# Layer-2 column attention: four-slot probability buffer with a later reuse wait, and a two-step arithmetic adjacency mask on GpSimd

A Trainium2 kernel in raw Bass, reviewed for correctness before it was run.

## The reference

~~~python
import numpy as np
import jax
import jax.numpy as jnp
def _softmax(x, axis=-1):
    return jax.nn.softmax(x, axis=axis)
def _gelu(x):
    return jax.nn.gelu(x, approximate=True)
def _silu(x):
    return jax.nn.silu(x)
def _sigmoid(x):
    return jax.nn.sigmoid(x)
def _layernorm(x, axis=-1, eps=1e-05):
    m = jnp.mean(x, axis=axis, keepdims=True)
    v = jnp.var(x, axis=axis, keepdims=True)
    return (x - m) / jnp.sqrt(v + eps)
def _scatter_add(tgt, idx, src, axis=0):
    return tgt.at[idx].add(src)
def _segment_sum(src, seg, n):
    return jax.ops.segment_sum(src, seg, n)
kernel_name = 'mk_adj_resnorm_d4_adj_r2_48a199'
def setup_inputs(seed: int=0):
    np.random.seed(seed)
    _w = jnp.asarray
    def _rec_inputs():
        import jax
        import jax.numpy as jnp
        _gk = jax.random.key(seed)
        x = -0.003407 + 1.001 * jax.random.normal(jax.random.fold_in(_gk, 1), (8, 1024, 64), jnp.float32)
        _w = (1.0 + jnp.arange(1024, dtype=jnp.float32)) ** (-0.5)
        _w = _w / _w.mean()
        _pij = jnp.clip(0.0078125 * _w[:, None] * _w[None, :], 0.0, 1.0)
        _a = jax.random.uniform(jax.random.fold_in(_gk, 2), (8, 1024, 1024)) < _pij
        adj = _a.astype(jnp.int32)
        return (x, adj)
    x, adj = _rec_inputs()
    def _L0_gnn_setup():
        import jax, jax.numpy as jnp
        import numpy as np
        NEG_INF = -1e+22
        key = jax.random.key(seed)
        k1, k2, k3, k4 = jax.random.split(key, 4)
        B, T, C, O = (2, 512, 64, 64)
        feat = jax.random.normal(k1, (B, T, C), dtype=jnp.float32)
        adj = jax.random.randint(k2, (B, T, T), 0, 2, dtype=jnp.int32)
        W1 = jax.random.normal(k3, (O, 2 * C), dtype=jnp.float32) * (2 * C) ** (-0.5)
        W2 = jax.random.normal(k4, (O,), dtype=jnp.float32) * O ** (-0.5)
        return {'feat': feat, 'adj': adj, 'W1': W1, 'W2': W2}
    _L0_gnn_all = _L0_gnn_setup()
    _L0_gnn_in = {k: v for k, v in _L0_gnn_all.items() if k in ('W1', 'W2')}
    del _L0_gnn_all
    def _L1_gnn_setup():
        import jax, jax.numpy as jnp
        import numpy as np
        SLOPE = 0.2
        def act(x):
            return jax.nn.leaky_relu(x, negative_slope=SLOPE)
        def _xavier(k, shape):
            fan_in, fan_out = (shape[0], shape[1])
            lim = float(np.sqrt(6.0 / (fan_in + fan_out)))
            return jax.random.uniform(k, shape, jnp.float32, -lim, lim)
        key = jax.random.key(seed)
        ks = jax.random.split(key, 8)
        B, N, C = (2, 512, 64)
        edge_attr = jax.random.normal(ks[0], (B, N, C), jnp.float32)
        edge_adj = jax.random.randint(ks[1], (B, N, N), 0, 2).astype(jnp.int32)
        U2 = _xavier(ks[2], (C, C))
        W2 = _xavier(ks[3], (C, C))
        yita = _xavier(ks[4], (C, 1))
        beta = _xavier(ks[5], (1, 1))
        linW = _xavier(ks[6], (C, C))
        linb = jax.random.uniform(ks[7], (C,), jnp.float32, -0.1, 0.1)
        return dict(edge_attr=edge_attr, edge_adj=edge_adj, e_max=1, U2=U2, W2=W2, yita=yita, beta=beta, linW=linW, linb=linb)
    _L1_gnn_all = _L1_gnn_setup()
    _L1_gnn_in = {k: v for k, v in _L1_gnn_all.items() if k in ('U2', 'W2', 'yita', 'beta', 'linW', 'linb')}
    del _L1_gnn_all
    def _L2_gnn_setup():
        import jax, jax.numpy as jnp
        import numpy as np
        NEG_BIG = -9000000000000000.0
        key = jax.random.key(seed)
        ks = jax.random.split(key, 6)
        B, N, C, F = (4, 2048, 64, 64)
        x = jax.random.normal(ks[0], (B, N, C), dtype=jnp.float32)
        adj = jax.random.randint(ks[1], (B, N, N), 0, 2, dtype=jnp.int32)
        W1 = jax.random.normal(ks[2], (C, F), dtype=jnp.float32) * (1.0 / np.sqrt(C))
        b1 = jnp.zeros((F,), dtype=jnp.float32)
        a1 = jax.random.normal(ks[3], (F,), dtype=jnp.float32) * (1.0 / np.sqrt(F))
        ba1 = jnp.zeros((1,), dtype=jnp.float32)
        a2 = jax.random.normal(ks[4], (F,), dtype=jnp.float32) * (1.0 / np.sqrt(F))
        ba2 = jnp.zeros((1,), dtype=jnp.float32)
        return {'x': x, 'adj': adj, 'W1': W1, 'b1': b1, 'a1': a1, 'ba1': ba1, 'a2': a2, 'ba2': ba2}
    _L2_gnn_all = _L2_gnn_setup()
    _L2_gnn_in = {k: v for k, v in _L2_gnn_all.items() if k in ('W1', 'b1', 'a1', 'ba1', 'a2', 'ba2')}
    del _L2_gnn_all
    def _L3_gnn_setup():
        import jax, jax.numpy as jnp
        import numpy as np
        B, M, D, H, NBT = (128, 128, 64, 8, 5)
        NEG_SLOPE = 0.2
        key = jax.random.key(seed)
        ks = jax.random.split(key, 10)
        s = 1.0 / np.sqrt(D)
        sp = 1.0 / np.sqrt(D * H)
        return {'atom_embeddings': jax.random.normal(ks[0], (B, M, D), dtype=jnp.float32), 'edges': jax.random.randint(ks[1], (B, M, M), 0, NBT, dtype=jnp.int32), 'Wq': jax.random.normal(ks[2], (D, D * H), dtype=jnp.float32) * s, 'bq': jnp.zeros((D * H,), dtype=jnp.float32), 'Wk': jax.random.normal(ks[3], (D, D * H), dtype=jnp.float32) * s, 'bk': jnp.zeros((D * H,), dtype=jnp.float32), 'Wv': jax.random.normal(ks[4], (D, D * H), dtype=jnp.float32) * s, 'bv': jnp.zeros((D * H,), dtype=jnp.float32), 'edge_bias': jax.random.normal(ks[5], (NBT, H), dtype=jnp.float32) * 0.1, 'Wp': jax.random.normal(ks[6], (D * H, D), dtype=jnp.float32) * sp, 'bp': jnp.zeros((D,), dtype=jnp.float32)}
    _L3_gnn_all = _L3_gnn_setup()
    _L3_gnn_in = {k: v for k, v in _L3_gnn_all.items() if k in ('Wq', 'bq', 'Wk', 'bk', 'Wv', 'bv', 'edge_bias', 'Wp', 'bp')}
    del _L3_gnn_all
    return {'x': x, 'adj': adj, 'L0_gnn_W1': _L0_gnn_in['W1'], 'L0_gnn_W2': _L0_gnn_in['W2'], 'L1_gnn_U2': _L1_gnn_in['U2'], 'L1_gnn_W2': _L1_gnn_in['W2'], 'L1_gnn_yita': _L1_gnn_in['yita'], 'L1_gnn_beta': _L1_gnn_in['beta'], 'L1_gnn_linW': _L1_gnn_in['linW'], 'L1_gnn_linb': _L1_gnn_in['linb'], 'L2_gnn_W1': _L2_gnn_in['W1'], 'L2_gnn_b1': _L2_gnn_in['b1'], 'L2_gnn_a1': _L2_gnn_in['a1'], 'L2_gnn_ba1': _L2_gnn_in['ba1'], 'L2_gnn_a2': _L2_gnn_in['a2'], 'L2_gnn_ba2': _L2_gnn_in['ba2'], 'L3_gnn_Wq': _L3_gnn_in['Wq'], 'L3_gnn_bq': _L3_gnn_in['bq'], 'L3_gnn_Wk': _L3_gnn_in['Wk'], 'L3_gnn_bk': _L3_gnn_in['bk'], 'L3_gnn_Wv': _L3_gnn_in['Wv'], 'L3_gnn_bv': _L3_gnn_in['bv'], 'L3_gnn_edge_bias': _L3_gnn_in['edge_bias'], 'L3_gnn_Wp': _L3_gnn_in['Wp'], 'L3_gnn_bp': _L3_gnn_in['bp']}
def reference(x, adj, L0_gnn_W1, L0_gnn_W2, L1_gnn_U2, L1_gnn_W2, L1_gnn_yita, L1_gnn_beta, L1_gnn_linW, L1_gnn_linb, L2_gnn_W1, L2_gnn_b1, L2_gnn_a1, L2_gnn_ba1, L2_gnn_a2, L2_gnn_ba2, L3_gnn_Wq, L3_gnn_bq, L3_gnn_Wk, L3_gnn_bk, L3_gnn_Wv, L3_gnn_bv, L3_gnn_edge_bias, L3_gnn_Wp, L3_gnn_bp):
    import jax
    import jax.numpy as jnp
    def _L0_gnn_ref(feat, adj, W1, W2):
        import jax, jax.numpy as jnp
        import numpy as np
        NEG_INF = -1e+22
        C = feat.shape[-1]
        W1a, W1b = (W1[:, :C], W1[:, C:])
        fa = jnp.einsum('btc,oc->bto', feat, W1a)
        fb = jnp.einsum('btc,oc->bto', feat, W1b)
        h = jax.nn.relu(fa[:, :, None, :] + fb[:, None, :, :])
        att = jnp.einsum('bijo,o->bij', h, W2)
        mask = jnp.where(adj > 0, 0.0, NEG_INF).astype(att.dtype)
        att = jax.nn.softmax(att + mask, axis=-1)
        return jnp.einsum('bij,bjc->bic', att, feat)
    def _L1_gnn_ref(edge_attr, edge_adj, e_max, U2, W2, yita, beta, linW, linb):
        import jax, jax.numpy as jnp
        import numpy as np
        SLOPE = 0.2
        def act(x):
            return jax.nn.leaky_relu(x, negative_slope=SLOPE)
        def _xavier(k, shape):
            fan_in, fan_out = (shape[0], shape[1])
            lim = float(np.sqrt(6.0 / (fan_in + fan_out)))
            return jax.random.uniform(k, shape, jnp.float32, -lim, lim)
        vu = edge_attr @ U2
        iv = edge_attr @ W2
        lr = act(vu[:, :, None, :] + iv[:, None, :, :])
        scores = jnp.einsum('bijc,c->bij', lr, yita[:, 0])
        scores = jnp.where(edge_adj > 0, scores, jnp.float32(-1000000000000.0))
        alpha = jax.nn.softmax(scores, axis=2)
        agg = act(jnp.einsum('bij,bjc->bic', alpha, edge_attr))
        emb = act((agg + (1.0 + beta[0, 0]) * edge_attr) @ linW.T + linb)
        return emb
    def _L2_gnn_ref(x, adj, W1, b1, a1, ba1, a2, ba2):
        import jax, jax.numpy as jnp
        import numpy as np
        NEG_BIG = -9000000000000000.0
        seq_fts = jnp.einsum('bnc,cf->bnf', x, W1) + b1
        f1 = seq_fts @ a1 + ba1[0]
        f2 = seq_fts @ a2 + ba2[0]
        logits = f1[:, None, :] + f2[:, :, None]
        logits = jax.nn.leaky_relu(logits, negative_slope=0.01)
        attention = jnp.where(adj > 0, logits, jnp.float32(NEG_BIG))
        coefs = jax.nn.softmax(attention, axis=1)
        ret = jnp.einsum('bij,bjf->bif', coefs, seq_fts)
        return jax.nn.elu(ret)
    def _L3_gnn_ref(atom_embeddings, edges, Wq, bq, Wk, bk, Wv, bv, edge_bias, Wp, bp):
        import jax, jax.numpy as jnp
        import numpy as np
        B, M, D, H, NBT = (128, 128, 64, 8, 5)
        NEG_SLOPE = 0.2
        b, m, d = atom_embeddings.shape
        h = edge_bias.shape[1]
        q = (atom_embeddings @ Wq + bq).reshape(b, m, h, d)
        k = (atom_embeddings @ Wk + bk).reshape(b, m, h, d)
        v = (atom_embeddings @ Wv + bv).reshape(b, m, h, d)
        scale = 1.0 / jnp.sqrt(jnp.asarray(d, dtype=q.dtype))
        scores = jnp.einsum('bmhd,bnhd->bhmn', q, k) * scale
        scores = scores + jnp.transpose(edge_bias[edges], (0, 3, 1, 2))
        scores = jax.nn.leaky_relu(scores, NEG_SLOPE)
        mask = (edges > 0)[:, None, :, :]
        scores = jnp.where(mask, scores, jnp.asarray(-1000000000.0, dtype=scores.dtype))
        attn = jax.nn.softmax(scores, axis=-1)
        out = jnp.einsum('bhmn,bnhd->bmhd', attn, v).reshape(b, m, h * d)
        return out @ Wp + bp
    x = _layernorm(x + _L0_gnn_ref(x, adj, L0_gnn_W1, L0_gnn_W2), axis=-1)
    x = _layernorm(x + _L1_gnn_ref(x, adj, 1, L1_gnn_U2, L1_gnn_W2, L1_gnn_yita, L1_gnn_beta, L1_gnn_linW, L1_gnn_linb), axis=-1)
    x = _layernorm(x + _L2_gnn_ref(x, adj, L2_gnn_W1, L2_gnn_b1, L2_gnn_a1, L2_gnn_ba1, L2_gnn_a2, L2_gnn_ba2), axis=-1)
    x = _layernorm(x + _L3_gnn_ref(x, adj, L3_gnn_Wq, L3_gnn_bq, L3_gnn_Wk, L3_gnn_bk, L3_gnn_Wv, L3_gnn_bv, L3_gnn_edge_bias, L3_gnn_Wp, L3_gnn_bp), axis=-1)
    return x
_drawn_inputs = setup_inputs
def setup_inputs(seed=0):
    import zlib
    import numpy as np
    out = dict(_drawn_inputs(seed))
    spreads = {'L2_gnn_b1': (0.0, 0.1),
     'L3_gnn_bq': (0.0, 0.324),
     'L3_gnn_bk': (0.0, 0.783),
     'L3_gnn_bv': (0.0, 0.1),
     'L3_gnn_bp': (0.0, 0.1)}
    factors = {'L3_gnn_edge_bias': 3.896}
    for name, (base, spread) in spreads.items():
        noise = np.random.default_rng([zlib.crc32(name.encode()), seed]).standard_normal(out[name].shape)
        drawn = base * np.exp(spread * noise) if base else spread * noise
        out[name] = jnp.asarray(drawn.astype(out[name].dtype))
    for name, factor in factors.items():
        out[name] = (out[name] * factor).astype(out[name].dtype)
    return out
~~~

## The kernel before

This version passed the check below.

Parts that the change does not touch are left out, as marked.

~~~python
import numpy as np
from contextlib import ExitStack
import concourse.bass as bass
from concourse import mybir
F32 = mybir.dt.float32
BF16 = mybir.dt.bfloat16
I32 = mybir.dt.int32
ALU = mybir.AluOpType
ACT = mybir.ActivationFunctionType
P = 128
C = 64
HALF = 512
NEG = -1.0e30
LOWEST = -3.0e38
EPS = 1e-5
GAT_SLOPE = 0.2
L2_SLOPE = 0.01
GROUPS = 16
SLOTS = 4
def act_share(g):
    return (3,) if g % 2 == 0 else (2, 3)
ACT_PER_TILE = sum(len(act_share(g)) for g in range(GROUPS))
DVE_PER_TILE = 4 * GROUPS - ACT_PER_TILE
# ... lines 24 to 27 left out
def project_nodes(nc, src, dst, lin, w_a, w_b, w_t, X, B2, A2, TB, work, ident, nb, n):
# ... lines 29 to 31 left out
    with ExitStack() as ctx:
        sem = lambda s: ctx.enter_context(nc.semaphore(s))
        pX = ctx.enter_context(nc.psum_tensor(f"{lin}pX", [C, n], F32))
        pB = ctx.enter_context(nc.psum_tensor(f"{lin}pB", [P, n], F32))
        pA = ctx.enter_context(nc.psum_tensor(f"{lin}pA", [P, n // 2], F32))
        pT = ctx.enter_context(nc.psum_tensor(f"{lin}pT", [P, n], F32))
# ... lines 38 to 91 left out
def additive_attention(nc, name, adj, X, XN, B2, A2, TB, w_sel, hidden, adj_in, mask, Z, PT, small, ident,
                       lin, nb, n):
    tiles = n // P
    T = nb * tiles
    rows = n // 2
    with ExitStack() as ctx:
        sem = lambda s: ctx.enter_context(nc.semaphore(name + s))
        psS = [ctx.enter_context(nc.psum_tensor(f"{name}psS{i}", [P, n], F32)) for i in range(2)]
        psT = ctx.enter_context(nc.psum_tensor(f"{name}psT", [P, n], F32))
        psO = ctx.enter_context(nc.psum_tensor(f"{name}psO", [P, HALF], F32))
        psU = ctx.enter_context(nc.psum_tensor(f"{name}psU", [P, HALF], F32))
# ... lines 103 to 120 left out
        def _(sp):
            def load(k, slot):
                sp.dma_start(adj_in[:, slot, :], adj[bass.ds(k * P, P), :]).then_inc(adj_loaded[slot], 16)
            load(0, 0)
            load(1, 1)
# ... lines 126 to 130 left out
        def _(gp):
            def make_mask(k, m, slot, first):
# ... lines 133 to 136 left out
                gp.tensor_scalar(mask[:, slot, :], adj_in[:, slot, :], 0.0, NEG,
                                 ALU.is_le, ALU.mult).then_inc(mask_raw, 1)
                if TB is not None:
                    gp.wait_ge(mask_raw, k + 1)
                    gp.tensor_tensor(mask[:, slot, :], mask[:, slot, :],
                                     TB[:, bass.ds((k // tiles) * n, n)], ALU.add).then_inc(mask_ready, 1)
            def inverse_deviation(k):
                gp.wait_ge(var_ready, k + 1)
                gp.nop(nofuse=True)
                gp.tensor_scalar(vare, mv[:, 1:2], EPS, 1.0, ALU.add, ALU.mult).then_inc(eps_added, 1)
                gp.wait_ge(eps_added, k + 1)
                gp.tensor_tensor(rstd, vare, halfc, ALU.pow).then_inc(rstd_ready, 1)
# ... lines 149 to 157 left out
        def _(act):
            def hidden_units(k, first):
                made = 0
                for g in range(GROUPS):
                    for q in act_share(g):
# ... lines 163 to 165 left out
                        act.activation(hidden[:, g % SLOTS, q, :], B2[:, bass.ds((k // tiles) * n, n)], ACT.Relu,
                                       bias=A2[:, bass.ds(pair, 1)]).then_inc(hid_act, 1)
                        made += 1
                    yield g
            def exponentials(k):
                act.wait_ge(max_ready, k + 1)
                act.activation(Z[:, :], Z[:, :], ACT.Exp, bias=negm, accum_out=den).then_inc(probs_ready, 1)
            def copy_turned(k):
                act.wait_ge(probs_turned, k + 1)
                act.wait_ge(agg_ready, k)
                act.activation(PT[:, 0:HALF], psT[:, 0:HALF], ACT.Copy).then_inc(turned_act, 1)
            def copy_u(k):
                act.wait_ge(u_turned, k + 1)
# ... lines 179 to 194 left out
        def _(dve):
            steps = 3 if lin is None else 7
            def hidden_units(k, first):
                for g in range(GROUPS):
                    if not (first and g < SLOTS):
                        dve.wait_ge(hid_used, k * GROUPS + g - SLOTS + 1)
                    for q in range(4):
# ... lines 202 to 204 left out
                        dve.tensor_scalar(hidden[:, g % SLOTS, q, :], B2[:, bass.ds((k // tiles) * n, n)],
                                          A2[:, bass.ds(pair, 1)], 0.0, ALU.add, ALU.max).then_inc(hid_dve, 1)
                    yield g
            def masked_max(k, par):
                dve.wait_ge(hid_used, (k + 1) * GROUPS)
                dve.wait_ge(mask_ready, k + 1)
                dve.wait_ge(probs_turned, k)
                dve.nop(nofuse=True)
                dve.tensor_tensor_reduce(out=Z[:, :], in0=psS[par][:, :], in1=mask[:, par, :], scale=1.0,
                                         scalar=LOWEST, op0=ALU.add, op1=ALU.max, accum_out=mx).then_inc(mask_used, 1)
                dve.wait_ge(mask_used, k + 1)
                dve.wait_ge(probs_ready, k)
                dve.tensor_scalar(negm, mx, -1.0, None, ALU.mult).then_inc(max_ready, 1)
            def copy_turned(k, par):
                dve.wait_ge(probs_turned, k + 1)
                dve.tensor_copy(PT[:, HALF:n], psT[:, HALF:n]).then_inc(turned_dve, 1)
            def step(k, i, ins):
                ins.then_inc(dve_step, 1)
                dve.wait_ge(dve_step, k * steps + i + 1)
            def norm_in(k, i):
                step(k, i, dve.bn_stats(stats, y))
                dve.nop(nofuse=True)
                dve.bn_aggr(mv, stats).then_inc(var_ready, 1)
            def layer_norm(k, par):
                dve.wait_ge(rstd_ready, k + 1)
                dve.tensor_scalar(XN[:, bass.ds(k * C, C)], y, mv[:, 0:1], rstd,
                                  ALU.subtract, ALU.mult).then_inc(x_written, 1)
            def weighted_plain(k, par):
                dve.wait_ge(agg_ready, k + 1)
                dve.wait_ge(x_written, k)
# ... lines 235 to 237 left out
                norm_in(k, 2)
            def weighted_lin(k, par):
                dve.wait_ge(agg_ready, k + 1)
                step(k, 0, dve.reciprocal(rden, den))
# ... lines 242 to 244 left out
                dve.scalar_tensor_tensor(out=agg, in0=xt(k), scalar=lin["beta1"], in1=agg,
                                         op0=ALU.mult, op1=ALU.add).then_inc(u_ready, 1)
            def after_lin(k, par):
                dve.wait_ge(lin_ready, k + 1)
                dve.wait_ge(x_written, k)
# ... lines 250 to 256 left out
            else:
                posts = {3: masked_max, 8: copy_turned, 11: weighted_lin, 14: after_lin, 15: layer_norm}
            def tile(k, first, post, par):
                for g in hidden_units(k, first):
                    if post and g in posts:
# ... lines 262 to 270 left out
        def _(pe):
# ... lines 272 to 297 left out
            if lin is not None:
                posts[9] = turn_u
                posts[11] = linear
            def tile(k, par, first, post):
                if not first:
                    pe.wait_ge(mask_used, k - 1)
# ... lines 304 to 322 left out
HEADS = 8
PAIRS = HEADS // 2
EDGE_TYPES = 5
def multi_head_attention(nc, adj, out, w, X, buf, ident, nb, n):
    tiles = n // P
    STEPS = tiles * HEADS
    BODY = 2 * HEADS
    UNITS = STEPS // 2
# ... lines 331 to 339 left out
    with ExitStack() as ctx:
        sem = lambda s: ctx.enter_context(nc.semaphore("m3" + s))
        psS = [ctx.enter_context(nc.psum_tensor(f"m3S{i}", [P, n], F32)) for i in range(2)]
        psT = ctx.enter_context(nc.psum_tensor("m3T", [P, n], F32))
        psO = ctx.enter_context(nc.psum_tensor("m3O", [P, HALF], F32))
        psQ = ctx.enter_context(nc.psum_tensor("m3Q", [P, PAIRS, P], F32))
# ... lines 346 to 404 left out
        def _(gp):
            for signal in (mask_ready, bias_ready, eps_added, rstd_ready):
                gp.sem_inc(signal, 1)
            with gp.Fori(0, nb) as b:
                def make_mask(d, s):
# ... lines 410 to 412 left out
                    gp.nop(nofuse=True)
                    gp.tensor_scalar(maskf[:, :], adj_in[:, t, :], 0.0, NEG, ALU.is_le, ALU.mult).then_inc(mask_ready, 1)
                    gp.wait_ge(mask_ready, before(b, tiles, d, 2, t + 1, 0))
                def add_bias(d, s):
                    gp.wait_ge(max_ready, before(b, STEPS, d, BODY, s, 1))
                    gp.nop(nofuse=True)
                    h = s % HEADS
                    gp.tensor_scalar(biased[:, s % 2, :], maskf[:, :], w["edge8"][:, h:h + 1], 1.0,
                                     ALU.add, ALU.mult).then_inc(bias_ready, 1)
                def inverse_deviation(d, s):
                    k = before(b, tiles, d, 2, s // HEADS + 1, 0)
                    gp.wait_ge(var_ready, k)
                    gp.nop(nofuse=True)
                    gp.tensor_scalar(vare, mv[:, 1:2], EPS, 1.0, ALU.add, ALU.mult).then_inc(eps_added, 1)
                    gp.wait_ge(eps_added, k)
                    gp.tensor_tensor(rstd, vare, halfc, ALU.pow).then_inc(rstd_ready, 1)
# ... lines 429 to 518 left out
        def _(act):
            for signal in (staged, k_out, probs_ready, copied, r_ready):
                act.sem_inc(signal, 1)
            with act.Fori(0, nb) as b:
                act.wait_ge(x_turned, b + 1)
                act.activation(xs, X[:, bass.ds(b * tiles * C, tiles * C)], ACT.Copy).then_inc(staged, 1)
                for h in range(PAIRS):
                    act.wait_ge(k_made, b * PAIRS + h + 2)
                    act.activation(K[:, h, :], psS[h % 2][:, :], ACT.Identity, bias=w["bk"][:, h:h + 1]).then_inc(k_out, 1)
                def exponentials(d, s):
                    act.wait_ge(leaky_ready, before(b, STEPS, d, BODY, s + 1, 0))
# ... lines 530 to 543 left out
        def _(dve):
            for signal in (xT_ready, v_out, q_ready, max_ready, low_ready, leaky_ready, inverted, inv_ready, o_ready, y_step, var_ready, y_ready):
                dve.sem_inc(signal, 1)
            with dve.Fori(0, nb) as b:
                dve.wait_ge(x_turned, b + 2)
                dve.tensor_copy(xT, psT[0:C, :]).then_inc(xT_ready, 1)
                for j in range(tiles):
                    dve.wait_ge(v_made, b * tiles + j + 2)
                    dve.tensor_tensor(V[:, j, :], psT[:, (j % 2) * HALF:(j % 2 + 1) * HALF], w["bv"],
                                      ALU.add).then_inc(v_out, 1)
                def copy_queries(d, s):
                    t = s // HEADS
                    dve.wait_ge(q_made, before(b, tiles, d, 2, t + 1, 0))
                    dve.wait_ge(scored, before(b, STEPS, d, BODY, s, HEADS))
                    dve.tensor_tensor(Q[:, t, :, :], psQ[:, :, :], w["bq"].to_broadcast([P, PAIRS, P]),
                                      ALU.add).then_inc(q_ready, 1)
                def masked_leaky(d, s):
                    k1 = before(b, STEPS, d, BODY, s + 1, 0)
# ... lines 562 to 568 left out
                    dve.wait_ge(max_ready, k1)
                    dve.tensor_scalar(low(s), mx(s), -GAT_SLOPE, None, ALU.mult).then_inc(low_ready, 1)
                    dve.wait_ge(low_ready, k1)
                    dve.scalar_tensor_tensor(out=negm(s), in0=mx(s), scalar=-1.0, in1=low(s),
                                             op0=ALU.mult, op1=ALU.min)
                    dve.scalar_tensor_tensor(out=Z[:, s % 4, :], in0=Z[:, s % 4, :], scalar=GAT_SLOPE,
                                             in1=Z[:, s % 4, :], op0=ALU.mult, op1=ALU.max).then_inc(leaky_ready, 1)
                def invert(d, s):
                    u = s // 2
# ... lines 578 to 585 left out
                def normalise(d, s):
# ... lines 587 to 589 left out
                    dve.wait_ge(projected, before(b, tiles, d, 2, t, 1))
                    dve.tensor_tensor(OT[:, t, h, :], psO[:, 0:P], R, ALU.mult).then_inc(o_ready, 1)
                def norm_in(d, s):
                    t = s // HEADS
                    y1 = before(b, 3 * tiles, d, 6, 3 * t + 1, 0)
                    dve.wait_ge(projected, before(b, tiles, d, 2, t + 1, 0))
                    dve.tensor_tensor(y, psY, w["bp"], ALU.add).then_inc(y_step, 1)
                    dve.wait_ge(y_step, y1)
                    dve.tensor_tensor(y, y, X[:, bass.ds((b * tiles + d * 2 + t) * C, C)], ALU.add).then_inc(y_step, 1)
                    dve.wait_ge(y_step, y1 + 1)
                    dve.bn_stats(stats, y).then_inc(y_step, 1)
# ... lines 601 to 603 left out
                def norm_out(d, s):
                    t = s // HEADS
                    dve.wait_ge(rstd_ready, before(b, tiles, d, 2, t + 1, 0))
                    dve.wait_ge(stored[t], b * (8 * tiles) + d * 16 + 1)
                    dve.tensor_scalar(yn[:, t, :], y, mv[:, 0:1], rstd, ALU.subtract, ALU.mult).then_inc(y_ready, 1)
                pipeline(dve, [(7, 2, 1, normalise), (0, HEADS, 0, copy_queries), (11, HEADS, HEADS - 1, norm_in),
                               (13, HEADS, HEADS - 1, norm_out), (5, 2, 1, invert), (1, 1, 0, masked_leaky)])
def load_constants(nc, ins, loads, zeros, ident, identb, small):
    with ExitStack() as ctx:
        sem = lambda s: ctx.enter_context(nc.semaphore(s))
# ... lines 614 to 635 left out
def build(nc, a, out, nb, n, stages=4):
    tiles = n // P
    adj = a["adj"]
    with ExitStack() as ctx:
        sb = lambda name, shape, dt=F32: ctx.enter_context(nc.sbuf_tensor(name, shape, dt))
        X = [sb("x_even", [P, nb * tiles * C]), sb("x_odd", [P, nb * tiles * C])]
        ident, identb, small = sb("ident", [P, P]), sb("identb", [P, P], BF16), sb("small", [P, 320])
        with ExitStack() as gat:
            sg = lambda name, shape, dt=F32: gat.enter_context(nc.sbuf_tensor(name, shape, dt))
            B2, A2 = sg("B2", [P, nb * n]), sg("A2", [P, nb * n // 2])
            TB = sg("TB", [P, nb * n])
            hidden = sg("hidden", [P, SLOTS, 4, n])
            adj_in, mask = sg("adj_in", [P, 2, n], I32), sg("mask", [P, 2, n])
            Z, PT = sg("Z", [P, n]), sg("PT", [P, n])
            work = hidden[:, 0, :, :].rearrange("p q n -> p (q n)")
            w_sel = [sg("w_sel0", [P, 62]), sg("w_sel1", [P, 62])]
            w_a, w_b = sg("w_a", [C, 2, P]), sg("w_b", [C, P])
            w_t, lin_w, lin_b, beta = sg("w_t", [C, P]), sg("lin_w", [C, C]), sg("lin_b", [P, C]), sg("beta", [P, 1])
            ycol = sg("ycol", [C, 1])
            xv = a["x"].rearrange("(t p) c -> p t c", p=P)
            loads = [(X[0][:, :].rearrange("p (t c) -> p t c", c=C), xv)]
            for i, name in enumerate(("L0_gnn_W2", "L1_gnn_yita")):
                loads += [(w_sel[i][0:C, 30:31], a[name]), (w_sel[i][C:P, 31:32], a[name])]
            loads += [(w_a[:, 0, 0:C], a["L0_aT"]), (w_a[:, 1, C:P], a["L0_aT"]),
                      (w_b[:, 0:C], a["L0_bT"]), (w_b[:, C:P], a["L0_bT"]),
                      (lin_w[:, :], a["L1_gnn_linWT"]), (lin_b[:, :], a["L1_gnn_linb"].to_broadcast([P, C])),
                      (beta[:, :], a["L1_gnn_beta"].to_broadcast([P, 1])), (ycol[:, :], a["L1_gnn_yita"])]
            load_constants(nc, a, loads, [w_sel[0][:, :], w_sel[1][:, :], w_a[:, :, :]], ident[:, :], identb[:, :], small)
            project_nodes(nc, X[0], None, "L0", w_a, w_b[:, :], None, X[0], B2, A2, None, work, ident[:, :], nb, n)
            additive_attention(nc, "L0", adj, X[0], X[1], B2, A2, None, w_sel[0], hidden, adj_in, mask, Z, PT,
                               small, ident[:, :], None, nb, n)
            layer1_constants(nc, [(w_a[:, 0, 0:C], a["L1_gnn_U2"]), (w_a[:, 1, C:P], a["L1_gnn_U2"]),
                                  (w_b[:, 0:C], a["L1_gnn_W2"]), (w_b[:, C:P], a["L1_gnn_W2"])],
                             w_sel[1], w_t, ycol, beta)
            project_nodes(nc, X[1], None, "L1", w_a, w_b[:, :], w_t[:, :], X[1], B2, A2, TB, work, ident[:, :], nb, n)
            additive_attention(nc, "L1", adj, X[1], X[0], B2, A2, TB, w_sel[1], hidden, adj_in, mask, Z, PT,
                               small, ident[:, :], dict(w=lin_w[:, :], bias=lin_b[:, :], beta1=beta[:, :]), nb, n)
        cur = 0
        if stages == 2:
            store_rows(nc, X[0], out, nb * tiles)
            return
        with ExitStack() as l2:
            sg = lambda name, shape, dt=F32: l2.enter_context(nc.sbuf_tensor(name, shape, dt))
            F2 = sg("F2", [P, n])
            F2B, F1, SEQ = sg("F2B", [P, nb * n]), sg("F1", [P, nb * tiles]), sg("SEQ", [P, nb * tiles * C])
            RET, work = sg("RET", [C, nb * n]), sg("work2", [P, 3072])
            adj_in, maskb = sg("adj_in2", [P, 2, n], I32), sg("maskb", [P, 2, n], BF16)
            U, Y = sg("U", [P, 2, n]), sg("Y", [P, 2, n])
            w1, b1col, b1row, a1 = sg("w1", [C, C]), sg("b1col", [C, 1]), sg("b1row", [P, 1, C]), sg("a1", [C, 1])
            a2 = sg("a2", [C, 1])
            a2B, ba1, ba2 = sg("a2B", [C, P]), sg("ba1", [P, 1]), sg("ba2", [P, 1])
            w = dict(W1=w1[:, :], b1col=b1col[:, :], b1row=b1row[:, :, :], a1=a1[:, :], a2B=a2B[:, :],
                     ba1=ba1[:, :], ba2=ba2[:, :])
            load_weights(nc, "w2", [(w1[:, :], a["L2_gnn_W1"]), (b1col[:, :], a["L2_b1col"]),
                              (b1row[:, 0, :], a["L2_b1row"].to_broadcast([P, C])), (a1[:, :], a["L2_a1col"]),
                              (a2[:, :], a["L2_a2col"]),
                              (ba1[:, :], a["L2_ba1"].to_broadcast([P, 1])),
                              (ba2[:, :], a["L2_ba2"].to_broadcast([P, 1]))],
                         [(a2B[:, :], a2[:, :].to_broadcast([C, P]))])
            project_layer2(nc, w, X[0], F2B, F1, SEQ, work, ident[:, :], nb, n)
            column_attention(nc, adj, F2B, F2, F1, SEQ, RET, adj_in, maskb, U, Y, small, identb[:, :], nb, n)
            finish_layer2(nc, RET, X[0], X[1], work, small, ident[:, :], nb, n)
        if stages == 3:
            store_rows(nc, X[1], out, nb * tiles)
            return
        with ExitStack() as l3:
            sg = lambda name, shape, dt=F32: l3.enter_context(nc.sbuf_tensor(name, shape, dt))
            buf = dict(K=sg("K", [P, PAIRS, n]), V=sg("V", [P, tiles, HEADS * C]), Q=sg("Q", [P, 2, PAIRS, P]),
                       xs=sg("xs", [P, tiles * C])[:, :], xT=sg("xT", [C, n])[:, :],
                       adj_in=sg("adj_in3", [P, 2, n], I32), maskf=sg("maskf", [P, n]), biased=sg("biased", [P, 2, n]),
                       Z=sg("Z3", [P, 4, n]), PT=sg("PT3", [P, 4, n]), rd=sg("rd", [P, 2, 2]),
                       rinv=sg("rinv", [P, 2, P]), R=sg("R", [P, P])[:, :], OT=sg("OT", [P, 2, PAIRS, P]),
                       y=sg("y3", [P, C])[:, :], yn=sg("yn", [P, 2, C]), small=small)
            wq, wk, wv, wp = sg("wq", [C, HEADS * C]), sg("wk", [C, HEADS * C]), sg("wv", [C, HEADS * C]), sg("wp", [P, PAIRS, C])
            bq, bk, bv, bp = sg("bq", [P, PAIRS, 1]), sg("bk", [P, PAIRS]), sg("bv", [P, HEADS * C]), sg("bp", [P, C])
            edge8 = sg("edge8", [P, EDGE_TYPES, HEADS])
            w = dict(Wq=wq[:, :], Wk=wk[:, :], Wv=wv[:, :], Wp=wp, bq=bq[:, :, :], bk=bk, bv=bv[:, :], bp=bp[:, :],
                     edge8=edge8[:, 1, :], scale=float(C) ** -0.5)
# ... lines 714 to 722 left out
def load_weights(nc, name, loads, spread=()):
    with ExitStack() as ctx:
        loaded = ctx.enter_context(nc.semaphore(name + "_loaded"))
# ... lines 726 to 742 left out
def layer1_constants(nc, loads, w_sel, w_t, ycol, beta):
    with ExitStack() as ctx:
        loaded, scaled = ctx.enter_context(nc.semaphore("w1_loaded")), ctx.enter_context(nc.semaphore("w1_scaled"))
# ... lines 746 to 758 left out
def store_rows(nc, X, out, tiles):
    with ExitStack() as ctx:
        stored = ctx.enter_context(nc.semaphore("stored"))
# ... lines 762 to 789 left out
def project_layer2(nc, w, X, F2B, F1, SEQ, work, ident, nb, n):
    tiles = n // P
    xs, xT, seqT = work[:, 0:tiles * C], work[0:C, 1024:1024 + n], work[0:C, 2048:2048 + n]
    with ExitStack() as ctx:
        sem = lambda s: ctx.enter_context(nc.semaphore("p2" + s))
        pX = ctx.enter_context(nc.psum_tensor("p2X", [C, n], F32))
        pT = ctx.enter_context(nc.psum_tensor("p2T", [C, n], F32))
        pF = ctx.enter_context(nc.psum_tensor("p2F", [P, n], F32))
        pS = ctx.enter_context(nc.psum_tensor("p2S", [P, tiles * C], F32))
        p1 = ctx.enter_context(nc.psum_tensor("p21", [P, HALF], F32))
# ... lines 800 to 804 left out
        def _(act):
            for signal in (staged, seqT_out, f2_out,):
                act.sem_inc(signal, 1)
            with act.Fori(0, nb) as b:
# ... lines 809 to 811 left out
                act.wait_ge(f_made, b + 1)
                act.activation(seqT, pT[:, :], ACT.Identity, bias=w["b1col"]).then_inc(seqT_out, 1)
                act.wait_ge(f_made, b + 2)
                act.activation(F2B[:, bass.ds(b * n, n)], pF[:, :], ACT.Identity, bias=w["ba2"]).then_inc(f2_out, 1)
        @block.vector
        def _(dve):
            for signal in (xT_ready, seq_out, f1_out,):
                dve.sem_inc(signal, 1)
            with dve.Fori(0, nb) as b:
# ... lines 821 to 824 left out
                dve.tensor_tensor(SEQ[:, bass.ds(b * tiles * C, tiles * C)].rearrange("p (t c) -> p t c", c=C),
                                  pS[:, :].rearrange("p (t c) -> p t c", c=C),
                                  w["b1row"].to_broadcast([P, tiles, C]), ALU.add).then_inc(seq_out, 1)
                dve.wait_ge(f_made, b + 2)
                dve.tensor_scalar(F1[:, bass.ds(b * tiles, tiles)], p1[:, 0:tiles], w["ba1"], None,
                                  ALU.add).then_inc(f1_out, 1)
        @block.tensor
        def _(pe):
            for signal in (transposed, seqT_made, seq_made, f_made,):
                pe.sem_inc(signal, 1)
            with pe.Fori(0, nb) as b:
# ... lines 836 to 842 left out
                pe.wait_ge(seqT_out, b + 1)
                pe.nop(nofuse=True)
                for h in range(n // HALF):
                    last = pe.matmul(pT[:, h * HALF:(h + 1) * HALF], w["W1"], xT[:, h * HALF:(h + 1) * HALF],
                                     start=True, stop=True)
                last.then_inc(seqT_made, 1)
                pe.wait_ge(seq_out, b + 1)
                for t in range(tiles):
                    last = pe.matmul(pS[:, t * C:(t + 1) * C], xT[:, t * P:(t + 1) * P], w["W1"],
                                     start=True, stop=True)
                last.then_inc(seq_made, 1)
                pe.wait_ge(seqT_out, b + 2)
                pe.wait_ge(f2_out, b + 1)
                pe.wait_ge(f1_out, b + 1)
                for h in range(n // HALF):
                    pe.matmul(pF[:, h * HALF:(h + 1) * HALF], w["a2B"], seqT[:, h * HALF:(h + 1) * HALF],
                              start=True, stop=True)
                for t in range(tiles):
                    last = pe.matmul(p1[:, t:t + 1], seqT[:, t * P:(t + 1) * P], w["a1"], start=True, stop=True)
                last.then_inc(f_made, 1)
def column_attention(nc, adj, F2B, F2, F1, SEQ, RET, adj_in, maskb, U, Y, small, identb, nb, n):
    tiles = n // P
    T = nb * tiles
    with ExitStack() as ctx:
        sem = lambda s: ctx.enter_context(nc.semaphore("c2" + s))
        pM = [ctx.enter_context(nc.psum_tensor(f"c2M{i}", [P, n], BF16)) for i in range(2)]
        pR = ctx.enter_context(nc.psum_tensor("c2R", [C, n], F32))
        adj_loaded = [sem(f"adj_loaded{i}") for i in range(2)]
        mask_ready, mask_turned, max_ready, shifted = (
            sem("mask_ready"), sem("mask_turned"), sem("max_ready"), sem("shifted"))
        leaky_ready, probs_ready, seq_scaled, summed, ret_out = (
            sem("leaky_ready"), sem("probs_ready"), sem("seq_scaled"), sem("summed"), sem("ret_out"))
        dve_step, inverted, f2_ready = sem("dve_step"), sem("inverted"), sem("f2_ready")
        col = lambda i, par: small[:, 16 + 2 * i + par:17 + 2 * i + par]
        scaled = [small[:, 64:128], small[:, 128:192]]
        block = ctx.enter_context(nc.Block())
        def pipeline(eng, stages):
            deepest = max(lag for lag, _ in stages)
            def at(b, j, first):
                for lag, what in stages:
                    if j >= lag:
                        what(b, j - lag, first and j == lag)
                    elif not first:
                        what(b - 1, j - lag + tiles, False)
            for j in range(tiles):
                at(0, j, True)
            if nb > 1:
                with eng.Fori(1, nb) as b:
                    for j in range(tiles):
                        at(b, j, False)
            for j in range(deepest):
                for lag, what in stages:
                    if j < lag:
                        what(nb - 1, j - lag + tiles, False)
        @block.sync
        def _(sp):
            def load(b, j, first):
                if not (isinstance(b, int) and b == 0 and j < 2):
                    sp.wait_ge(mask_ready, b * tiles + j - 1)
                sp.dma_start(adj_in[:, j % 2, :].rearrange("p (t c) -> p t c", c=P),
                             adj[bass.ds(b * n, n), j * P:(j + 1) * P].rearrange("(t p) c -> p t c", p=P)
                             ).then_inc(adj_loaded[j % 2], 16)
            pipeline(sp, [(0, load)])
        @block.gpsimd
        def _(gp):
            def make_mask(b, j, first):
                gp.wait_ge(adj_loaded[j % 2], 16 * (b * (tiles // 2) + j // 2 + 1))
                if not (isinstance(b, int) and b == 0 and j < 2):
                    gp.wait_ge(mask_turned, b * tiles + j - 1)
                gp.nop(nofuse=True)
                gp.tensor_scalar(maskb[:, j % 2, :], adj_in[:, j % 2, :], 0.0, NEG,
                                 ALU.is_le, ALU.mult).then_inc(mask_ready, 1)
            pipeline(gp, [(0, make_mask)])
        @block.tensor
        def _(pe):
            def turn(b, j, first):
                pe.wait_ge(mask_ready, b * tiles + j + 1)
                if not (isinstance(b, int) and b == 0 and j < 2):
                    pe.wait_ge(max_ready, b * tiles + j - 1)
                pe.nop(nofuse=True)
                for t in range(tiles):
                    last = pe.transpose(pM[j % 2][:, t * P:(t + 1) * P], maskb[:, j % 2, t * P:(t + 1) * P], identb)
                last.then_inc(mask_turned, 1)
            def weigh(b, j, first):
                pe.wait_ge(seq_scaled, b * tiles + j + 1)
                if j == 0:
                    pe.wait_ge(ret_out, b)
                for h in range(n // HALF):
                    last = pe.matmul(pR[:, h * HALF:(h + 1) * HALF], scaled[j % 2],
                                     Y[:, j % 2, h * HALF:(h + 1) * HALF], start=j == 0, stop=j == tiles - 1)
                last.then_inc(summed, 1)
            pipeline(pe, [(0, turn), (2, weigh)])
        @block.vector
        def _(dve):
            def masked_max(b, j, first):
                k, par = b * tiles + j, j % 2
                if j == 0:
                    dve.wait_ge(f2_ready, b + 1)
                dve.wait_ge(mask_turned, k + 1)
                if not (isinstance(b, int) and b == 0 and j < 2):
                    dve.wait_ge(shifted, k - 1)
                    dve.wait_ge(probs_ready, k - 1)
                dve.nop(nofuse=True)
                dve.tensor_tensor_reduce(out=U[:, par, :], in0=pM[par][:, :], in1=F2[:, :],
                                         scale=1.0, scalar=LOWEST, op0=ALU.add, op1=ALU.max,
                                         accum_out=col(0, par)).then_inc(max_ready, 1)
                dve.wait_ge(max_ready, k + 1)
                dve.tensor_tensor(col(1, par), col(0, par), F1[:, bass.ds(k, 1)], ALU.add).then_inc(dve_step, 1)
                dve.wait_ge(dve_step, dve_count(b, j, 0))
                dve.tensor_scalar(col(2, par), col(1, par), -L2_SLOPE, None, ALU.mult).then_inc(dve_step, 1)
                dve.wait_ge(dve_step, dve_count(b, j, 1))
                dve.scalar_tensor_tensor(out=col(3, par), in0=col(1, par), scalar=-1.0, in1=col(2, par),
                                         op0=ALU.mult, op1=ALU.min)
            def dve_count(b, j, i):
                return 2 * (b * tiles + j) + i + 1
            def leaky(b, j, first):
                k, par = b * tiles + j, j % 2
                dve.wait_ge(shifted, k + 1)
                dve.scalar_tensor_tensor(out=Y[:, par, :], in0=Y[:, par, :], scalar=L2_SLOPE, in1=Y[:, par, :],
                                         op0=ALU.mult, op1=ALU.max).then_inc(leaky_ready, 1)
            def scale_seq(b, j, first):
                k, par = b * tiles + j, j % 2
                dve.wait_ge(probs_ready, k + 1)
                if not (isinstance(b, int) and b == 0 and j < 2):
                    dve.wait_ge(summed, k - 1)
                dve.reciprocal(col(5, par), col(4, par)).then_inc(inverted, 1)
                dve.wait_ge(inverted, k + 1)
                dve.tensor_scalar(scaled[par], SEQ[:, bass.ds(k * C, C)], col(5, par), None,
                                  ALU.mult).then_inc(seq_scaled, 1)
            pipeline(dve, [(0, masked_max), (1, leaky), (2, scale_seq)])
        @block.scalar
        def _(act):
            def shift(b, j, first):
                k, par = b * tiles + j, j % 2
                act.wait_ge(max_ready, k + 1)
                if not (isinstance(b, int) and b == 0 and j < 2):
                    act.wait_ge(summed, k - 1)
                act.activation(Y[:, par, :], U[:, par, :], ACT.Identity,
                               bias=F1[:, bass.ds(k, 1)]).then_inc(shifted, 1)
            def exponentials(b, j, first):
                k, par = b * tiles + j, j % 2
                act.wait_ge(leaky_ready, k + 1)
                act.activation(Y[:, par, :], Y[:, par, :], ACT.Exp, bias=col(3, par),
                               accum_out=col(4, par)).then_inc(probs_ready, 1)
            def batch_f2(b, j, first):
                if j == 0:
                    act.wait_ge(max_ready, b * tiles)
                    act.activation(F2[:, :], F2B[:, bass.ds(b * n, n)], ACT.Copy).then_inc(f2_ready, 1)
            def evict(b, j, first):
                if j == tiles - 1:
                    act.wait_ge(summed, b * tiles + tiles)
                    act.activation(RET[:, bass.ds(b * n, n)], pR[:, :], ACT.Copy).then_inc(ret_out, 1)
            pipeline(act, [(0, batch_f2), (0, shift), (1, exponentials), (2, evict)])
def finish_layer2(nc, RET, X, XN, work, small, ident, nb, n):
    tiles = n // P
    neg, y = work[0:C, 0:n], work[:, 1024:1024 + tiles * C]
    stats = work[:, 1536:1536 + 6 * tiles].rearrange("p (t s) -> p t s", s=6)
    mv = work[:, 1600:1600 + 2 * tiles].rearrange("p (t s) -> p t s", s=2)
    vare, rstd, halfc = work[:, 1632:1640], work[:, 1640:1648], small[:, 8:9].to_broadcast([P, tiles])
    with ExitStack() as ctx:
        sem = lambda s: ctx.enter_context(nc.semaphore("f2" + s))
        pE = ctx.enter_context(nc.psum_tensor("f2E", [P, tiles * C], F32))
        neg_ready, exp_ready, elu_ready, turned = sem("neg_ready"), sem("exp_ready"), sem("elu_ready"), sem("turned")
        y_ready, stats_ready, var_ready, eps_added, rstd_ready, written = (
            sem("y_ready"), sem("stats_ready"), sem("var_ready"), sem("eps_added"), sem("rstd_ready"), sem("written"))
        block = ctx.enter_context(nc.Block())
        @block.scalar
        def _(act):
            with act.Fori(0, nb) as b:
                act.wait_ge(neg_ready, b + 1)
                act.activation(neg, neg, ACT.Exp).then_inc(exp_ready, 1)
        @block.tensor
        def _(pe):
            with pe.Fori(0, nb) as b:
                pe.wait_ge(elu_ready, b + 1)
                pe.nop(nofuse=True)
                for t in range(tiles):
                    last = pe.transpose(pE[:, t * C:(t + 1) * C], neg[:, t * P:(t + 1) * P], ident[0:C, 0:C])
                last.then_inc(turned, 1)
        @block.gpsimd
        def _(gp):
            with gp.Fori(0, nb) as b:
                gp.wait_ge(var_ready, b + 1)
                gp.nop(nofuse=True)
                gp.tensor_scalar(vare, mv[:, :, 1], EPS, 1.0, ALU.add, ALU.mult).then_inc(eps_added, 1)
                gp.wait_ge(eps_added, b + 1)
                gp.tensor_tensor(rstd, vare, halfc, ALU.pow).then_inc(rstd_ready, 1)
        @block.vector
        def _(dve):
            with dve.Fori(0, nb) as b:
                ret = RET[:, bass.ds(b * n, n)]
                dve.tensor_scalar(neg, ret, 0.0, None, ALU.min).then_inc(neg_ready, 1)
                dve.wait_ge(exp_ready, b + 1)
                dve.scalar_tensor_tensor(out=neg, in0=ret, scalar=0.0, in1=neg, op0=ALU.max,
                                         op1=ALU.add).then_inc(elu_ready, 1)
                dve.wait_ge(turned, b + 1)
                dve.scalar_tensor_tensor(out=y, in0=pE[:, :], scalar=-1.0, in1=X[:, bass.ds(b * tiles * C, tiles * C)],
                                         op0=ALU.add, op1=ALU.add).then_inc(y_ready, 1)
                dve.wait_ge(y_ready, b + 1)
                for t in range(tiles):
# ... lines 1043 to 1054 left out
def kernel(**inputs):
# ... lines 1056 to 1060 left out
    args = {name: nc.dram_tensor(name, v.shape, mybir.dt.from_np(v.dtype), kind="ExternalInput").ap()
            for name, v in arrays.items()}
    out = nc.dram_tensor("out", (nb * n, C), F32, kind="ExternalOutput").ap()
# ... lines 1064 to 1067 left out
~~~

## The change

The change gives the column-attention stage four slots for `Y` instead of two, so that ScalarE's `shift` may run up to four tiles ahead of the matmul that consumes the probabilities. `shift` now waits for the matmul of tile k-4 rather than k-2. GpSimd builds the additive mask by clamping the adjacency to 0 or 1 and then mapping it linearly to `NEG` or 0, with a new semaphore `mask_binary` between the two instructions.

~~~diff
--- before.py
+++ after.py
@@ -679,9 +679,9 @@
             F2 = sg("F2", [P, n])
             F2B, F1, SEQ = sg("F2B", [P, nb * n]), sg("F1", [P, nb * tiles]), sg("SEQ", [P, nb * tiles * C])
             RET, work = sg("RET", [C, nb * n]), sg("work2", [P, 3072])
             adj_in, maskb = sg("adj_in2", [P, 2, n], I32), sg("maskb", [P, 2, n], BF16)
-            U, Y = sg("U", [P, 2, n]), sg("Y", [P, 2, n])
+            U, Y = sg("U", [P, 2, n]), sg("Y", [P, 4, n])
             w1, b1col, b1row, a1 = sg("w1", [C, C]), sg("b1col", [C, 1]), sg("b1row", [P, 1, C]), sg("a1", [C, 1])
             a2 = sg("a2", [C, 1])
             a2B, ba1, ba2 = sg("a2B", [C, P]), sg("ba1", [P, 1]), sg("ba2", [P, 1])
             w = dict(W1=w1[:, :], b1col=b1col[:, :], b1row=b1row[:, :, :], a1=a1[:, :], a2B=a2B[:, :],
@@ -871,8 +871,9 @@
         mask_ready, mask_turned, max_ready, shifted = (
             sem("mask_ready"), sem("mask_turned"), sem("max_ready"), sem("shifted"))
         leaky_ready, probs_ready, seq_scaled, summed, ret_out = (
             sem("leaky_ready"), sem("probs_ready"), sem("seq_scaled"), sem("summed"), sem("ret_out"))
+        mask_binary = sem("mask_binary")
         dve_step, inverted, f2_ready = sem("dve_step"), sem("inverted"), sem("f2_ready")
         col = lambda i, par: small[:, 16 + 2 * i + par:17 + 2 * i + par]
         scaled = [small[:, 64:128], small[:, 128:192]]
         block = ctx.enter_context(nc.Block())
@@ -909,10 +910,14 @@
                 gp.wait_ge(adj_loaded[j % 2], 16 * (b * (tiles // 2) + j // 2 + 1))
                 if not (isinstance(b, int) and b == 0 and j < 2):
                     gp.wait_ge(mask_turned, b * tiles + j - 1)
                 gp.nop(nofuse=True)
-                gp.tensor_scalar(maskb[:, j % 2, :], adj_in[:, j % 2, :], 0.0, NEG,
-                                 ALU.is_le, ALU.mult).then_inc(mask_ready, 1)
+                gp.tensor_scalar(maskb[:, j % 2, :], adj_in[:, j % 2, :], 1.0, 0.0,
+                                 ALU.min, ALU.max).then_inc(mask_binary, 1)
+                gp.wait_ge(mask_binary, b * tiles + j + 1)
+                gp.nop(nofuse=True)
+                gp.tensor_scalar(maskb[:, j % 2, :], maskb[:, j % 2, :], -NEG, NEG,
+                                 ALU.mult, ALU.add).then_inc(mask_ready, 1)
             pipeline(gp, [(0, make_mask)])
         @block.tensor
         def _(pe):
             def turn(b, j, first):
@@ -928,9 +933,9 @@
                 if j == 0:
                     pe.wait_ge(ret_out, b)
                 for h in range(n // HALF):
                     last = pe.matmul(pR[:, h * HALF:(h + 1) * HALF], scaled[j % 2],
-                                     Y[:, j % 2, h * HALF:(h + 1) * HALF], start=j == 0, stop=j == tiles - 1)
+                                     Y[:, j % 4, h * HALF:(h + 1) * HALF], start=j == 0, stop=j == tiles - 1)
                 last.then_inc(summed, 1)
             pipeline(pe, [(0, turn), (2, weigh)])
         @block.vector
         def _(dve):
@@ -957,9 +962,9 @@
                 return 2 * (b * tiles + j) + i + 1
             def leaky(b, j, first):
                 k, par = b * tiles + j, j % 2
                 dve.wait_ge(shifted, k + 1)
-                dve.scalar_tensor_tensor(out=Y[:, par, :], in0=Y[:, par, :], scalar=L2_SLOPE, in1=Y[:, par, :],
+                dve.scalar_tensor_tensor(out=Y[:, j % 4, :], in0=Y[:, j % 4, :], scalar=L2_SLOPE, in1=Y[:, j % 4, :],
                                          op0=ALU.mult, op1=ALU.max).then_inc(leaky_ready, 1)
             def scale_seq(b, j, first):
                 k, par = b * tiles + j, j % 2
                 dve.wait_ge(probs_ready, k + 1)
@@ -974,16 +979,16 @@
         def _(act):
             def shift(b, j, first):
                 k, par = b * tiles + j, j % 2
                 act.wait_ge(max_ready, k + 1)
-                if not (isinstance(b, int) and b == 0 and j < 2):
-                    act.wait_ge(summed, k - 1)
-                act.activation(Y[:, par, :], U[:, par, :], ACT.Identity,
+                if not (isinstance(b, int) and b == 0 and j < 4):
+                    act.wait_ge(summed, k - 3)
+                act.activation(Y[:, j % 4, :], U[:, par, :], ACT.Identity,
                                bias=F1[:, bass.ds(k, 1)]).then_inc(shifted, 1)
             def exponentials(b, j, first):
                 k, par = b * tiles + j, j % 2
                 act.wait_ge(leaky_ready, k + 1)
-                act.activation(Y[:, par, :], Y[:, par, :], ACT.Exp, bias=col(3, par),
+                act.activation(Y[:, j % 4, :], Y[:, j % 4, :], ACT.Exp, bias=col(3, par),
                                accum_out=col(4, par)).then_inc(probs_ready, 1)
             def batch_f2(b, j, first):
                 if j == 0:
                     act.wait_ge(max_ready, b * tiles)
~~~

## The check

The check is the build for the chip, then a run in the instruction-level simulator with its race detector on. The run must end, and the outputs must be finite and agree with the reference within bounds. The ways it can end:

A. it passes
B. a data race: two accesses to the same memory (SBUF, PSUM or DRAM) that nothing orders, a PSUM bank conflict among them
C. a semaphore race: a wait that different increments can meet, or an increment or clear that is not ordered with a wait and can change what the wait sees
D. deadlock or hang: instructions wait on each other for ever, whether the build finds the cycle, the simulator stops, or the run times out
E. NaN or inf turns up in an output or on the way
F. wrong values: finite, but they differ from the reference by more than the check allows
G. a read of memory that was never written or still holds another tile's data, or an access out of bounds
H. the build refuses the kernel: no space, an operand or instruction that the hardware rules do not allow, or a check of the builder such as low-precision accumulation
I. the chip stops the program with an error

## The review, before the run

Sizes: nb = 8, n = 1024, tiles = 8, so k = 8b + j runs from 0 to 63.

**Y slots.** `shift(k)` writes `Y[:, j % 4, :]`. Since 8 is a multiple of 4, slot j % 4 equals k % 4 across batch boundaries, including the lagged calls `what(b - 1, j - lag + tiles, False)`. `leaky`, `exponentials` and the matmul in `weigh` all use `j % 4`, so no user is left on `par`.

The last reader of a slot is `weigh(k-4)`, which raises `summed` to k-3. `act.wait_ge(summed, k - 3)` is exactly that count. The wait is skipped only for integer b == 0 and j < 4, the first use of each slot. At k = 4 it waits for 1; at b = 1, j = 0 it waits for 5.

Within a tile the order is `shifted` k+1, `leaky_ready` k+1, `probs_ready` k+1, `seq_scaled` k+1, then PE. All of these are unchanged.

**What the old wait ordered besides Y.** This deserves the least trust, because `summed >= k-1` also told ScalarE that `scale_seq(k-2)` had finished, and several buffers still have two slots.

- `col(4, par)`: `exponentials(k)` writes it through `accum_out`, and `reciprocal` of tile k-2 reads it. `exponentials(k)` waits for `leaky_ready` k+1. VectorE issues `scale_seq(k-2)` in step k and `leaky(k)` in step k+1. Between them stands `dve.wait_ge(inverted, k + 1)`, evaluated for tile k-2, so the reciprocal is complete before `leaky(k)` starts. The order survives in the loop and in the drain: `scale_seq(61)` precedes `leaky(63)`.
- `col(3, par)`: `masked_max(k)` rewrites it only after `probs_ready >= k-1`, so `exponentials(k-2)` has read it.
- `U[:, par, :]`: `masked_max(k)` waits for `shifted >= k-1`.
- `scaled[par]`: `scale_seq(k)` still waits for `summed >= k-1`.
- `F2`: `batch_f2` waits for `max_ready >= 8b`, independent of `summed`.
- `pR`: `evict` waits for `summed` 8b+8, and the next batch's first `weigh` waits for `ret_out`.

**Mask.** The first instruction reads `adj_in` and writes `maskb`. `gp.wait_ge(mask_binary, b * tiles + j + 1)` matches one increment per tile, all from GpSimd. The in-place second instruction therefore sees finished data. The Trainium skill's GPSIMD page warns that consecutive Pool instructions do not form a barrier between the cores; the wait covers that too.

`mask_ready` moves to the second instruction. The sync engine's reuse of `adj_in` after `mask_ready >= k-1` therefore follows both instructions of tile k-2. `maskb` reuse is held by `mask_turned >= k-1` before the first instruction. The PE transpose waits for `mask_ready` k+1 and cannot see the 0/1 intermediate.

**Numerics.** Adjacency is 0 or 1. The clamp yields 0 or 1, exact in bf16. Then 1 × 1e30 − 1e30 is exactly 0 in fp32, and 0 × 1e30 − 1e30 is `NEG`, rounded to bf16 as before. No infinity appears, and the mask bits equal the old ones.

**Deadlock.** The Y change only weakens a wait. `mask_binary` is raised by the instruction just before its wait on the same engine. No new cycle.

**Space.** `Y` grows from 8 to 16 KiB per partition. Live in this stage: X pair 32, `F2` 4, `F2B` 32, `SEQ` 16, `RET` 32, `work2` 12, `adj_in2` 8, `maskb` 4, `U` 8, `Y` 16, plus a few KiB of small tensors. That is near 168 KiB, against about 208 usable by the Trainium skill's SBUF page. The GAT buffers are released first.

**PSUM.** No tensor, bank or access order there changes; `pM` and `pR` keep their waits.

**Build.** `min`/`max` with an int32 input and `mult`/`add` in place on bf16 are new operator pairs for GpSimd here. Both operands are in SBUF, and the same instruction already takes int32 in and bf16 out. A refusal is a small residual risk.

Chances: A 0.90, B 0.03, C 0.01, D 0.01, E 0.01, F 0.01, G 0.01, H 0.02, I 0.00.

Forecast: A.

## The result

The version passed the check.

## Which parts matter

Each of these was run through the same check:

- the change without its part at lines 913 to 914 (from `gp.tensor_scalar(maskb[:, j % 2, :], adj_in[:, j % 2, :], 0.0, NEG,`) of the kernel before: passed the check
- the change without its part at lines 932 to 932 (from `Y[:, j % 2, h * HALF:(h + 1) * HALF], start=j == 0, stop=j == tiles - `) of the kernel before: failed with a data race ("RaceCondition: Single-core race (core 0) / READ(Y) without proper synchronization with prior op WRITE(Y) which is Activation instruction #3465, but this READ is only synchronized with Activation instructions through #3464. / Prior Instruction I-6877 : ACT Activation wait:S[c2summed]>=1 out=[dt.float32@Y_set:[[4096, 128], [1, 1024]]] in=[dt.float32@U_set:[[2048, 128], [1, 1024]], dt.float32@F1_set+4:[[64, 128], [1, 1]], 1, 0] func=ActivationFunctionType.Identity  update:S[c2shifted]++1")
- the change without its part at lines 978 to 985 (from `if not (isinstance(b, int) and b == 0 and j < 2):`) of the kernel before: read memory that it had not written, or went out of bounds ("RuntimeError: Attempt to read data for sbuf tensor Y (id: 37) accessed memory that's potentially conflicting with /   - hidden (line 644, ")

## Why

The riskiest place is the reuse of a `Y` slot. ScalarE's `shift(k)` writes `Y[:, j % 4, :]`, whose previous tenant is tile k-4, and the last reader of that tenant is `weigh(k-4)` on the tensor engine. `last.then_inc(summed, 1)` raises `summed` to k-3 when that read is finished, and `act.wait_ge(summed, k - 3)` asks for exactly that count. The wait is skipped only for integer b equal to 0 and j below 4, where each slot has its first use. Since tiles is 8, j % 4 equals k % 4 over batch boundaries, so the lagged calls use the same slot as the straight ones.

Two runs show that the engines using `Y` must change index together. With the matmul left on `Y[:, j % 2, ...]`, the detector reported a race whose prior instruction carries `wait:S[c2summed]>=1` and writes the first slot of `Y`. On ScalarE only `shift` at k = 4 asks for 1: `evict` asks for 8 or more, and k - 3 = 1 gives k = 4. `weigh(2)` would then read slot 2 % 2 = 0, while the order before `shift(4)` reaches no further than `weigh(1)`: its own wait on `summed` gives `weigh(0)`, and `turn(4)`, which it follows through `max_ready` and `mask_turned`, stands after `weigh(1)` in the tensor engine's program.

The message's neighbouring numbers fit this. On ScalarE, `exponentials(2)` is followed directly by `shift(4)`, and the matmul is ordered only after the former, through `probs_ready` and `seq_scaled`. The weaker wait is therefore safe only when the reader uses four slots too.

With ScalarE's two functions put back to `par` and to the old wait, ScalarE writes only slots 0 and 1, while `leaky` reads `Y[:, j % 4, :]`. By the code, `leaky(2)` is the first to read slot 2, which nothing has written. The reported conflict with `hidden` agrees: that buffer belonged to the earlier stage. The message shown does not name the reading instruction, so the tile is read from the code.

The less visible risk is what the old wait `summed >= k-1` ordered besides `Y`. It also meant that `scale_seq(k-2)` was over, and `col(4, par)` still has two slots. `exponentials(k)` overwrites it. That is held by `act.wait_ge(leaky_ready, k + 1)`: on VectorE, `leaky(k)` comes one step after `scale_seq(k-2)`, which contains the wait on `inverted` after its reciprocal. The other two-slot buffers that ScalarE or `weigh` reads have waits of their own: `U` has `shifted`, `col(3, par)` has `probs_ready`, and `scaled` has VectorE's own `summed` wait. The full version passed with the race detector on, so the detector found none of them unordered; the particular chains named here come from reading.

In the mask, `gp.wait_ge(mask_binary, b * tiles + j + 1)` separates the two GpSimd instructions, with one increment per tile. `mask_ready` is raised by the second, so neither the transpose nor the reload of `adj_in` can start on the intermediate. For adjacency 0 or 1, the map gives `NEG` or 0. The run with the old one-instruction mask also passed, so the `Y` change does not depend on the mask rewrite; the mask rewrite without the `Y` change was not run.

A small slip that would plausibly break it is raising `mask_ready` from the first mask instruction. Skipping the wait for j below 5, or asking for k-4, need not break it: `shift(k)` also follows `turn(k)` through `max_ready` and `mask_turned`, and `turn(k)` stands after `weigh(k-3)` on the tensor engine, where matmuls complete in program order. None of these was run. Nor was the version without `mask_binary`'s wait, with `leaky` alone on `par`, or with `Y` at two slots. Whether the change makes the kernel faster is not shown.

## On a chip

No chip run is shown, so the real overlap of the engines and any gain from four slots stay open. The GPSIMD page of the Trainium skill says that consecutive Pool instructions are no barrier between cores; here the code waits on `mask_binary`, and both mask instructions cover the same partitions, so this hazard is closed by the code and not by the simulator pass.

## The review in hindsight

The forecast was right. The deciding step was to ask what `summed >= k-1` had ordered apart from `Y`, and to close `col(4, par)` through `leaky_ready` and the wait on `inverted`. The slot arithmetic was also sound: the review gave a wait of 1 at k = 4, and the race message of the run with the old matmul index shows that very value. The remark that no user of `Y` is left on `par` proved to be the essential check, since the two runs that restored one engine's old index both failed.

One statement is too strong: "the mask bits equal the old ones". The old form multiplies 0 by `NEG`, which under ordinary floating-point rules is negative zero, while 1e30 − 1e30 is positive zero. The difference is harmless, because the mask is only added to `F2`, but the claim should have been about values and not bits.

## What to carry to other kernels

When a buffer gets more slots and its reuse wait is relaxed, every engine that touches it must change index together: one reader left on the old modulus raced, and a writer left on it leaves the new slots unwritten. Work out the first trip on which the relaxed wait applies and name the read it releases. Then list the other two-slot buffers the old, stronger wait also covered, and find a separate wait for each.
